# First full version of the two-layer residual kernel: log-space gated scan layer, then a conditioned GRU layer, in hand-synchronised Bass

A Trainium2 kernel in raw Bass, reviewed for correctness before it was run.

## The reference

~~~python
import numpy as np
import jax
import jax.numpy as jnp
def _softmax(x, axis=-1):
    return jax.nn.softmax(x, axis=axis)
def _gelu(x):
    return jax.nn.gelu(x, approximate=True)
def _silu(x):
    return jax.nn.silu(x)
def _sigmoid(x):
    return jax.nn.sigmoid(x)
def _layernorm(x, axis=-1, eps=1e-05):
    m = jnp.mean(x, axis=axis, keepdims=True)
    v = jnp.var(x, axis=axis, keepdims=True)
    return (x - m) / jnp.sqrt(v + eps)
def _scatter_add(tgt, idx, src, axis=0):
    return tgt.at[idx].add(src)
def _segment_sum(src, seg, n):
    return jax.ops.segment_sum(src, seg, n)
kernel_name = 'mk_cond_resid_d2_seqx_r2_5c0246'
def setup_inputs(seed: int=0):
    np.random.seed(seed)
    _w = jnp.asarray
    def _rec_inputs():
        import jax
        import jax.numpy as jnp
        _rk = jax.random.key(seed)
        x = -0.0003929 + 0.9999 * jax.random.normal(jax.random.fold_in(_rk, 1), (64, 128, 512), jnp.float32)
        _lenS = 128 - jax.random.randint(jax.random.fold_in(_rk, 7), (64,), 0, max(1, 128 // 4) + 1, jnp.int32)
        _lenS2 = 128 - jax.random.randint(jax.random.fold_in(_rk, 8), (64,), 0, max(1, 128 // 4) + 1, jnp.int32)
        cond_1024 = 0.00782532 + 1.00527 * jax.random.normal(jax.random.fold_in(_rk, 11), (64, 512), jnp.float32)
        return (x, cond_1024)
    x, cond_1024 = _rec_inputs()
    def _L0_cond_setup():
        import jax, jax.numpy as jnp
        import numpy as np
        EPS = 1e-08
        key = jax.random.key(seed)
        ks = jax.random.split(key, 8)
        B, S, D, H = (8, 1024, 512, 512)
        scale = 1.0 / np.sqrt(D)
        return {'input_seq': jax.random.normal(ks[0], (B, S, D), dtype=jnp.float32), 'initial_hidden': jax.random.normal(ks[1], (B, H), dtype=jnp.float32), 'W_f': jax.random.normal(ks[2], (H, D), dtype=jnp.float32) * scale, 'b_f': jnp.zeros((H,), dtype=jnp.float32), 'W_i': jax.random.normal(ks[3], (H, D), dtype=jnp.float32) * scale, 'b_i': jnp.zeros((H,), dtype=jnp.float32), 'W_h': jax.random.normal(ks[4], (H, D), dtype=jnp.float32) * scale, 'b_h': jnp.zeros((H,), dtype=jnp.float32)}
    _L0_cond_all = _L0_cond_setup()
    _L0_cond_in = {k: v for k, v in _L0_cond_all.items() if k in ('W_f', 'b_f', 'W_i', 'b_i', 'W_h', 'b_h')}
    del _L0_cond_all
    def _L1_cond_setup():
        import jax, jax.numpy as jnp
        import numpy as np
        B, T, D_IN, V_IN, E = (64, 128, 512, 512, 512)
        key = jax.random.key(seed)
        ks = jax.random.split(key, 16)
        s = 0.01
        return {'video': jax.random.normal(ks[0], (B, V_IN), jnp.float32), 'seq': jax.random.normal(ks[1], (B, T, D_IN), jnp.float32), 'W_z': jax.random.normal(ks[2], (D_IN, E), jnp.float32) * s, 'U_z': jax.random.normal(ks[3], (E, E), jnp.float32) * s, 'C_z': jax.random.normal(ks[4], (V_IN, E), jnp.float32) * s, 'b_z': jnp.zeros((E,), jnp.float32), 'W_r': jax.random.normal(ks[5], (D_IN, E), jnp.float32) * s, 'U_r': jax.random.normal(ks[6], (E, E), jnp.float32) * s, 'C_r': jax.random.normal(ks[7], (V_IN, E), jnp.float32) * s, 'b_r': jnp.zeros((E,), jnp.float32), 'W': jax.random.normal(ks[8], (D_IN, E), jnp.float32) * s, 'U': jax.random.normal(ks[9], (E, E), jnp.float32) * s, 'C': jax.random.normal(ks[10], (V_IN, E), jnp.float32) * s, 'b': jnp.zeros((E,), jnp.float32)}
    _L1_cond_all = _L1_cond_setup()
    _L1_cond_in = {k: v for k, v in _L1_cond_all.items() if k in ('W_z', 'U_z', 'C_z', 'b_z', 'W_r', 'U_r', 'C_r', 'b_r', 'W', 'U', 'C', 'b')}
    del _L1_cond_all
    return {'x': x, 'cond_1024': cond_1024, 'L0_cond_W_f': _L0_cond_in['W_f'], 'L0_cond_b_f': _L0_cond_in['b_f'], 'L0_cond_W_i': _L0_cond_in['W_i'], 'L0_cond_b_i': _L0_cond_in['b_i'], 'L0_cond_W_h': _L0_cond_in['W_h'], 'L0_cond_b_h': _L0_cond_in['b_h'], 'L1_cond_W_z': _L1_cond_in['W_z'], 'L1_cond_U_z': _L1_cond_in['U_z'], 'L1_cond_C_z': _L1_cond_in['C_z'], 'L1_cond_b_z': _L1_cond_in['b_z'], 'L1_cond_W_r': _L1_cond_in['W_r'], 'L1_cond_U_r': _L1_cond_in['U_r'], 'L1_cond_C_r': _L1_cond_in['C_r'], 'L1_cond_b_r': _L1_cond_in['b_r'], 'L1_cond_W': _L1_cond_in['W'], 'L1_cond_U': _L1_cond_in['U'], 'L1_cond_C': _L1_cond_in['C'], 'L1_cond_b': _L1_cond_in['b']}
def reference(x, cond_1024, L0_cond_W_f, L0_cond_b_f, L0_cond_W_i, L0_cond_b_i, L0_cond_W_h, L0_cond_b_h, L1_cond_W_z, L1_cond_U_z, L1_cond_C_z, L1_cond_b_z, L1_cond_W_r, L1_cond_U_r, L1_cond_C_r, L1_cond_b_r, L1_cond_W, L1_cond_U, L1_cond_C, L1_cond_b):
    import jax
    import jax.numpy as jnp
    def _L0_cond_ref(input_seq, initial_hidden, W_f, b_f, W_i, b_i, W_h, b_h):
        import jax, jax.numpy as jnp
        import numpy as np
        EPS = 1e-08
        forget_gate = jax.nn.sigmoid(jnp.einsum('bsd,hd->bsh', input_seq, W_f) + b_f)
        input_gate = jax.nn.sigmoid(jnp.einsum('bsd,hd->bsh', input_seq, W_i) + b_i)
        gate_sum = forget_gate + input_gate + EPS
        forget_norm = forget_gate / gate_sum
        input_norm = input_gate / gate_sum
        candidate = jnp.einsum('bsd,hd->bsh', input_seq, W_h) + b_h
        new_info = input_norm * candidate
        log_ret = jnp.log(forget_norm + EPS)
        log_cumprod = jnp.cumsum(log_ret, axis=1)
        B, _, H = log_cumprod.shape
        padded = jnp.concatenate([jnp.zeros((B, 1, H), dtype=log_cumprod.dtype), log_cumprod], axis=1)
        scaling = jnp.exp(log_cumprod[:, -1:, :] - padded[:, :-1, :])
        hidden = jnp.cumsum(scaling * new_info, axis=1)
        hidden = hidden + jnp.exp(log_cumprod) * initial_hidden[:, None, :]
        return hidden
    def _L1_cond_ref(video, seq, W_z, U_z, C_z, b_z, W_r, U_r, C_r, b_r, W, U, C, b):
        import jax, jax.numpy as jnp
        import numpy as np
        B, T, D_IN, V_IN, E = (64, 128, 512, 512, 512)
        vz = video @ C_z + b_z
        vr = video @ C_r + b_r
        vh = video @ C + b
        xz = jnp.einsum('btd,de->bte', seq, W_z)
        xr = jnp.einsum('btd,de->bte', seq, W_r)
        xh = jnp.einsum('btd,de->bte', seq, W)
        def step(h, xs):
            xzt, xrt, xht = xs
            z = jax.nn.sigmoid(xzt + h @ U_z + vz)
            r = jax.nn.sigmoid(xrt + h @ U_r + vr)
            hh = jnp.tanh(xht + r * h @ U + vh)
            h_new = (1.0 - z) * h + z * hh
            return (h_new, h_new)
        h0 = jnp.zeros((seq.shape[0], U.shape[0]), seq.dtype)
        xs = (jnp.swapaxes(xz, 0, 1), jnp.swapaxes(xr, 0, 1), jnp.swapaxes(xh, 0, 1))
        _, out_t = jax.lax.scan(step, h0, xs)
        return jnp.swapaxes(out_t, 0, 1)
    x = x + _L0_cond_ref(x, cond_1024, L0_cond_W_f, L0_cond_b_f, L0_cond_W_i, L0_cond_b_i, L0_cond_W_h, L0_cond_b_h)
    x = x + _L1_cond_ref(cond_1024, x, L1_cond_W_z, L1_cond_U_z, L1_cond_C_z, L1_cond_b_z, L1_cond_W_r, L1_cond_U_r, L1_cond_C_r, L1_cond_b_r, L1_cond_W, L1_cond_U, L1_cond_C, L1_cond_b)
    return x
_drawn_inputs = setup_inputs
def setup_inputs(seed=0):
    import zlib
    import numpy as np
    out = dict(_drawn_inputs(seed))
    spreads = {'L0_cond_b_f': (0.0, 2.0),
     'L0_cond_b_i': (0.0, 2.0),
     'L0_cond_b_h': (0.0, 2.0),
     'L1_cond_b_z': (0.0, 0.8),
     'L1_cond_b_r': (0.0, 2.0),
     'L1_cond_b': (0.0, 0.1)}
    factors = {'L0_cond_W_f': 3.786,
     'L0_cond_W_i': 3.747,
     'L1_cond_W_z': 3.801,
     'L1_cond_U_z': 8.0,
     'L1_cond_C_z': 4.603,
     'L1_cond_W_r': 54.827,
     'L1_cond_U_r': 64.0,
     'L1_cond_C_r': 39.856}
    for name, (base, spread) in spreads.items():
        noise = np.random.default_rng([zlib.crc32(name.encode()), seed]).standard_normal(out[name].shape)
        drawn = base * np.exp(spread * noise) if base else spread * noise
        out[name] = jnp.asarray(drawn.astype(out[name].dtype))
    for name, factor in factors.items():
        out[name] = (out[name] * factor).astype(out[name].dtype)
    return out
~~~

## The kernel

A first version; none has passed the check yet.

The kernel computes both residual layers in one launch. Layer 0 runs in 16 batch chunks: split-precision float32r gate matmuls, the log-space cumulative sum and the masked scan on VectorE, and the result goes to a DRAM scratch in time-major blocks. Layer 1 runs 128 recurrent steps with the state and U held as scaled fp16 high and low parts, while the next block's input projections fill the gaps on TensorE. A small recorder, `Queue`, numbers every tagged instruction and emits only the semaphore waits that an engine has not already passed.

~~~python
from contextlib import ExitStack
import concourse.bass as bass
from concourse import mybir
F32 = mybir.dt.float32
F32R = mybir.dt.float32r
F16 = mybir.dt.float16
I32 = mybir.dt.int32
ALU = mybir.AluOpType
ACT = mybir.ActivationFunctionType
AX = mybir.AxisListType
P = 128
KT = 4
B = 64
T = 128
NCH = 16
BC = B // NCH
TC = T // NCH
EPS = 1e-8
HS = 2.0 ** 14
LOOK = 5
FILL = 18
class Queue:
    def __init__(self):
        self.items = {e: [] for e in ("sync", "scalar", "vector", "tensor", "gpsimd")}
        self.count = {}
        self.mark = {}
        self.passed = {}
    def waits(self, eng, tags):
        need = []
        for tag in tags:
            if tag is None:
                continue
            sem, value = self.mark[tag]
            if self.passed.get((eng, sem), 0) < value:
                self.passed[eng, sem] = value
                need.append((sem, value))
        return need
    def op(self, eng, fn, waits=(), tag=None, sem=None, by=1):
        need = self.waits(eng, waits)
        if tag is not None or sem is not None:
            sem = sem or eng
            self.count[sem] = self.count.get(sem, 0) + by
            if tag is not None:
                assert tag not in self.mark, tag
                self.mark[tag] = (sem, self.count[sem])
        self.items[eng].append((fn, need, sem, by))
    def dma(self, eng, out, in_, sem, tag, waits=()):
        self.op(eng, lambda e: e.dma_start(out, in_), waits, tag, sem, 16)
    def flush(self, eng, e, sems):
        for fn, need, sem, by in self.items[eng]:
            for s, v in need:
                e.wait_ge(sems[s], v)
            ins = fn(e)
            if sem is not None:
                ins.then_inc(sems[sem], by)
def build(nc, x, cond, w1, b1, w2, u2, c2, b2, out):
    ctx = ExitStack()
    with ctx:
        def sb(name, n, dt=F32):
            return ctx.enter_context(nc.sbuf_tensor(name, [P, n], dt))
        q = Queue()
        x1d = nc.dram_tensor("x1_scratch", [NCH, P, NCH, KT * TC * BC], F32, kind="Internal").ap()
        W = sb("W", 2 * 3 * KT * 512, F32R)[:, :].rearrange("p (h g k n) -> p h g k n", h=2, g=3, k=KT)
        XS = sb("XS", 2 * 2 * KT * 512, F32R)[:, :].rearrange("p (s h k n) -> p s h k n", s=2, h=2, k=KT)
        XF = XS.bitcast(F32)
        WF = W.bitcast(F32)
        U = sb("U", 2 * 3 * KT * 512, F16)[:, :].rearrange("p (h g k n) -> p h g k n", h=2, g=3, k=KT)
        raw01 = sb("raw01", 2 * 2048)
        AR = sb("AR", 16640)
        raw = [raw01[:, 0:2048], raw01[:, 2048:4096], AR[:, 12288:14336], AR[:, 14336:16384]]
        x1c = [AR[:, 0:2048], AR[:, 2048:4096]]
        Fb = AR[:, 4096:5120]
        Ib = [AR[:, 5120:6144], AR[:, 6144:7168]]
        Gb = [AR[:, 7168:8192], AR[:, 8192:9216]]
        Eb = AR[:, 9216:10240]
        MK = AR[:, 10240:11264]
        Lb = sb("Lb", 8 * 129)[:, :]
        stage = [AR[:, 12288:14336], AR[:, 14336:16384]]
        XP = [AR[:, 6144 * i:6144 * (i + 1)].rearrange("p (g e n) -> p g e n", g=3, e=KT) for i in range(2)]
        CT = sb("CT", KT * B)[:, :].rearrange("p (k b) -> p k b", k=KT)
        B1 = sb("B1", 12)[:, :].rearrange("p (g e) -> p g e", g=3)
        B2 = sb("B2", 12)[:, :].rearrange("p (g e) -> p g e", g=3)
        V = sb("V", 12 * B)[:, :].rearrange("p (g e b) -> p g e b", g=3, e=KT)
        epsc = sb("epsc", 1)
        am = sb("am", 4)
        ag = sb("ag", 4)
        ee = sb("ee", 4)
        er = sb("er", 4)
        su = sb("su", 4)
        du = sb("du", 4)
        def tiles(name, dt=F32, n=1):
            a = sb(name, n * KT * B, dt)[:, :].rearrange("p (n e b) -> p n e b", n=n, e=KT)
            return [a[:, i] for i in range(n)]
        Hst = tiles("Hst", n=2)
        (hhi,), (hlo,), (rhi,), (rlo,) = (tiles(n, F16) for n in ("hhi", "hlo", "rhi", "rlo"))
        (prer,), (prez,), (preh,) = (tiles(n) for n in ("prer", "prez", "preh"))
        rg, zg, hg = prer, prez, preh
        (rf,), (am1,), (t1,) = (tiles(n) for n in ("rf", "am1", "t1"))
        hn = tiles("hn", n=2)
        ps = [ctx.enter_context(nc.psum_tensor(f"ps{i}", [P, 512], F32)) for i in range(8)]
        q.dma("sync", B1, b1, "d_b1", "b1")
        q.dma("sync", B2, b2, "d_b2", "b2")
        stage_src = [w1[0], w1[1], w1[2], u2[0], u2[1], u2[2], c2[0], c2[1], c2[2], w2[0], w2[1], w2[2]]
        def load_stage(n):
            q.dma("sync", stage[n % 2], stage_src[n], f"d_st{n % 2}", ("stage", n),
                  [("stage_used", n - 2)] if n >= 2 else [])
        def load_x(c):
            q.dma("sync", raw[c % 2], x[c], f"d_raw{c % 2}", ("x", c), [("plus_x", c - 2, 1)] if c >= 2 else [])
        load_stage(0)
        load_x(0)
        load_stage(1)
        q.dma("sync", CT, cond, "d_ct", "cond")
        load_x(1)
        q.op("gpsimd", lambda e: e.memset(MK, 1.0), tag="ones")
        q.op("gpsimd", lambda e: e.memset(MK.rearrange("p (s t) -> p s t", t=T)[:, :, 0:1], 0.0), ["ones"], "mask")
        q.op("gpsimd", lambda e: e.memset(Lb, 0.0), tag="Lzero")
        q.op("vector", lambda e: e.memset(Hst[1], 0.0), tag=("H", -1))
        q.op("vector", lambda e: e.memset(hhi, 0.0), tag=("hhi", -1, 0))
        q.op("vector", lambda e: e.memset(hlo, 0.0), tag=("hlo", -1))
        q.mark["hhi", -1, 1] = q.mark["hhi", -1, 0]
        def split_w(n, g, waits=()):
            s = stage[n % 2].rearrange("p (k n) -> p k n", k=KT)
            q.op("scalar", lambda e: e.activation(W[:, 0, g], s, ACT.Copy), [("stage", n), *waits], ("whi", n))
            q.op("vector", lambda e: e.tensor_tensor(W[:, 1, g], s, WF[:, 0, g], ALU.subtract),
                 [("whi", n), *waits], ("stage_used", n))
        def split_x(c):
            s = raw[c % 2].rearrange("p (k n) -> p k n", k=KT)
            free = [("pe", c - 2)] if c >= 2 else []
            q.op("scalar", lambda e: e.activation(XS[:, c % 2, 0], s, ACT.Copy), [("x", c), *free], ("xhi", c))
            q.op("vector", lambda e: e.tensor_tensor(XS[:, c % 2, 1], s, XF[:, c % 2, 0], ALU.subtract),
                 [("xhi", c), *free], ("xlo", c))
        split_w(0, 0)
        split_x(0)
        load_stage(2)
        split_w(1, 1)
        split_w(2, 2)
        load_stage(3)
        load_stage(4)
        def prepare_u(g):
            n = 3 + g
            s, c = stage[n % 2].rearrange("p (k n) -> p k n", k=KT), slice(g, g + 1)
            bits = ag[:, c].bitcast(I32)
            q.op("vector", lambda e: e.tensor_reduce(am[:, c], stage[n % 2], AX.X, ALU.max, apply_absolute_value=True),
                 [("stage", n)], ("u_max", g))
            q.op("gpsimd", lambda e: e.partition_all_reduce(ag[:, c], am[:, c], P, bass.bass_isa.ReduceOp.max),
                 [("u_max", g)], ("u_all", g))
            q.op("vector", lambda e: e.tensor_scalar(ee[:, c].bitcast(I32), bits, 0x7F800000, None, ALU.bitwise_and),
                 [("u_all", g)], ("u_exp", g))
            q.op("vector", lambda e: e.tensor_scalar(er[:, c], ee[:, c], 2.0 ** -90, None, ALU.max),
                 [("u_exp", g)], ("u_floor", g))
            q.op("vector", lambda e: e.tensor_scalar(du[:, c], er[:, c], 2.0 ** -28, None, ALU.mult),
                 [("u_floor", g)], ("u_down", g))
            q.op("vector", lambda e: e.reciprocal(ee[:, c], er[:, c]), [("u_floor", g)], ("u_rec", g))
            q.op("vector", lambda e: e.tensor_scalar(su[:, c], ee[:, c], 2.0 ** 14, None, ALU.mult),
                 [("u_rec", g)], ("u_up", g))
            q.op("scalar", lambda e: e.activation(U[:, 0, g], s, ACT.Copy, scale=su[:, c]), [("u_up", g)], ("uhi", g))
            q.op("vector", lambda e: e.scalar_tensor_tensor(out=U[:, 1, g], in0=s, scalar=su[:, c], in1=U[:, 0, g],
                                                            op0=ALU.mult, op1=ALU.subtract),
                 [("uhi", g), ("u_up", g)], ("stage_used", n))
            load_stage(n + 2)
        q.op("vector", lambda e: e.memset(epsc[:, :], EPS), tag="epsc")
        bank_free = [None] * 8
        bank_n = [0]
        final = [None]
        def take_bank():
            i = bank_n[0] % 8
            bank_n[0] += 1
            return i
        def mm(o, a, b, start, stop):
            return lambda e: e.matmul(o, a, b, start=start, stop=stop)
        def products(bank, g, e, xs, waits, tag):
            n = 0
            for k in range(KT):
                for wp, xp in ((0, 0), (1, 0), (0, 1)):
                    q.op("tensor", mm(ps[bank][:, :], W[:, wp, g, k, e * P:(e + 1) * P], XS[:, xs, xp, k, :],
                                      n == 0, n == 11), waits if n == 0 else (), tag if n == 11 else None)
                    n += 1
        def pair(c, h):
            par = (2 * c + h) % 2
            I, G = Ib[par], Gb[par]
            hp = (c, h - 1) if h else (c - 1, 1)
            first = c == 0 and h == 0
            prev = None if first else hp
            used = {}
            for a in range(2):
                e = 2 * h + a
                for g in range(3):
                    i = take_bank()
                    used[g, a] = i
                    w = [("xhi", c), ("xlo", c), bank_free[i]]
                    if c == 0:
                        w += [("whi", g), ("stage_used", g)]
                    products(i, g, e, c % 2, w, ("mm", c, e, g) if (e, g) != (3, 2) else ("pe", c))
                    if (e, g) == (3, 2):
                        q.mark["mm", c, e, g] = q.mark["pe", c]
                for g, dst in ((0, Fb), (1, I)):
                    w = [("mm", c, e, g), "b1"]
                    if prev:
                        w.append(("scan_l", *prev) if g == 0 else None)
                    if g == 1 and (2 * c + h) >= 2:
                        w.append(("scan_h", c - 1, h))
                    q.op("scalar", (lambda d, i, g, e: lambda en: en.activation(d, ps[i][:, :], ACT.Sigmoid,
                                                                                 bias=B1[:, g, e:e + 1]))
                         (dst[:, a * 512:(a + 1) * 512], used[g, a], g, e), w, ("sig", c, e, g))
                    bank_free[used[g, a]] = ("sig", c, e, g)
            q.op("vector", lambda e: e.scalar_tensor_tensor(out=G, in0=Fb, scalar=EPS, in1=I, op0=ALU.add, op1=ALU.add),
                 [("sig", c, 2 * h + 1, 1), ("x1", c - 1, 2 * h + 1) if c else None], ("gs", c, h))
            q.op("vector", lambda e: e.scalar_tensor_tensor(out=Fb, in0=G, scalar=EPS, in1=Fb, op0=ALU.mult, op1=ALU.add),
                 [("gs", c, h)], ("fe", c, h))
            for a in range(2):
                e = 2 * h + a
                i = used[2, a]
                q.op("vector", (lambda v, i, e: lambda en: en.scalar_tensor_tensor(
                    out=v, in0=ps[i][:, :], scalar=B1[:, 2, e:e + 1], in1=v, op0=ALU.add, op1=ALU.mult))
                    (I[:, a * 512:(a + 1) * 512], i, e), [("mm", c, e, 2), "b1", ("gs", c, h)], ("ni", c, e))
                bank_free[i] = ("ni", c, e)
            if final[0]:
                final[0]()
            q.op("scalar", lambda e: e.activation(Fb, Fb, ACT.Ln), [("fe", c, h)], ("ln_f", c, h))
            q.op("scalar", lambda e: e.activation(G, G, ACT.Ln), [("fe", c, h), ("gs", c, h)], ("ln_g", c, h))
            for s in range(8):
                z = slice(s * T, (s + 1) * T)
                q.op("vector", (lambda s, z: lambda e: e.tensor_tensor_scan(
                    Lb[:, s * 129 + 1:s * 129 + 129], Fb[:, z], G[:, z], 0.0, ALU.add, ALU.subtract))(s, z),
                    [("ln_f", c, h), ("ln_g", c, h), "Lzero", ("exp_l", *prev) if prev else None],
                    ("scan_l", c, h) if s == 7 else None)
            Ls = Lb.rearrange("p (s t) -> p s t", t=129)
            Gs = G.rearrange("p (s t) -> p s t", t=T)
            q.op("vector", lambda e: e.tensor_tensor(Gs, Ls[:, :, 0:T], Gs, ALU.add), [("scan_l", c, h)], ("arg", c, h))
            for s in range(8):
                q.op("scalar", (lambda s: lambda e: e.activation(
                    G[:, s * T:(s + 1) * T], G[:, s * T:(s + 1) * T], ACT.Exp,
                    bias=Lb[:, s * 129 + 128:s * 129 + 129], scale=-1.0))(s), [("arg", c, h), ("scan_l", c, h)],
                    ("exp_s", c, h) if s == 7 else None)
            Es = Eb.rearrange("p (s t) -> p s t", t=T)
            q.op("scalar", lambda e: e.activation(Es, Ls[:, :, 1:129], ACT.Exp),
                 [("scan_l", c, h), ("x1", prev[0], 2 * prev[1] + 1) if prev else None], ("exp_l", c, h))
            q.op("vector", lambda e: e.tensor_tensor(I, I, G, ALU.mult), [("exp_s", c, h), ("ni", c, 2 * h + 1)],
                 ("s", c, h))
            q.op("vector", lambda e: e.tensor_tensor_scan(G, MK, I, 0.0, ALU.mult, ALU.add), [("s", c, h), "mask"],
                 ("scan_h", c, h))
            E4 = Eb.rearrange("p (e b t) -> p e b t", e=2, b=BC)
            h0 = CT[:, 2 * h:2 * h + 2, BC * c:BC * (c + 1)].unsqueeze(3).to_broadcast([P, 2, BC, T])
            q.op("gpsimd", lambda e: e.tensor_tensor(E4, E4, h0, ALU.mult), [("exp_l", c, h), "cond"], ("h0", c, h))
            xr = raw[c % 2][:, h * 1024:(h + 1) * 1024]
            q.op("gpsimd", lambda e: e.tensor_tensor(Eb, Eb, xr, ALU.add), [("h0", c, h), ("x", c)], ("plus_x", c, h))
            def last():
                for a in range(2):
                    e = 2 * h + a
                    o = x1c[c % 2].rearrange("p (j e t b) -> p e b j t", j=NCH, e=KT, t=TC)[:, e]
                    g = G[:, a * 512:(a + 1) * 512].rearrange("p (b j t) -> p b j t", b=BC, j=NCH)
                    v = Eb[:, a * 512:(a + 1) * 512].rearrange("p (b j t) -> p b j t", b=BC, j=NCH)
                    q.op("vector", (lambda o, g, v: lambda en: en.tensor_tensor(o, g, v, ALU.add))(o, g, v),
                         [("plus_x", c, h), ("scan_h", c, h), ("x1d", c - 2) if c >= 2 else None], ("x1", c, e))
                if h == 1:
                    q.dma("sync", x1d[:, :, c, :].rearrange("j p n -> p j n"),
                          x1c[c % 2].rearrange("p (j n) -> p j n", j=NCH), f"d_x1d{c % 2}", ("x1d", c),
                          [("x1", c, 3), ("x1", c, 1)])
                    if c + 2 < NCH:
                        load_x(c + 2)
            final[0] = last
        for c in range(NCH):
            for h in range(2):
                pair(c, h)
                if h == 0 and c + 1 < NCH:
                    split_x(c + 1)
                if h == 0 and c in (2, 3, 4):
                    prepare_u(c - 2)
        final[0]()
        for g in range(3):
            n = 6 + g
            s = stage[n % 2].rearrange("p (k n) -> p k n", k=KT)
            i = take_bank()
            for e in range(KT):
                for k in range(KT):
                    last = (e, k) == (KT - 1, KT - 1)
                    q.op("tensor", (lambda i, e, k, s: lambda en: en.matmul(
                        ps[i][:, e * B:(e + 1) * B], s[:, k, e * P:(e + 1) * P], CT[:, k, :], start=k == 0,
                        stop=k == KT - 1))(i, e, k, s),
                        [("stage", n), "cond", bank_free[i]], ("stage_used", n) if last else None)
            for e in range(KT):
                q.op("vector", (lambda i, e, g: lambda en: en.tensor_scalar(
                    V[:, g, e], ps[i][:, e * B:(e + 1) * B], B2[:, g, e:e + 1], None, ALU.add))(i, e, g),
                    [("stage_used", n), "b2"], ("v", g) if e == KT - 1 else None)
            bank_free[i] = ("v", g)
            load_stage(n + 2)
        phase1_done = [("x1", NCH - 1, 3), ("exp_l", NCH - 1, 1), ("plus_x", NCH - 1, 1)]
        def load_x1(j):
            w = [("x1d", NCH - 1), ("x1d", NCH - 2)]
            w += [("plus_x", NCH - 1, 1), ("plus_x", NCH - 2, 1)] if j < 2 else []
            w += [("stage_used", 10), ("stage_used", 11)] if 2 <= j < 4 else []
            w += [("out", j - 4)] if j >= 4 else []
            q.dma("sync", raw[j % 4], x1d[j].rearrange("p c n -> p (c n)"), f"d_x1r{j % 4}", ("x1r", j), w)
        def split_x1(j, e):
            s = raw[j % 4].rearrange("p (c e t b) -> p e t c b", c=NCH, e=KT, t=TC)[:, e]
            hi, lo, hf = (v.rearrange("p (t c b) -> p t c b", t=TC, c=NCH)
                          for v in (XS[:, j % 2, 0, e], XS[:, j % 2, 1, e], XF[:, j % 2, 0, e]))
            free = [("pe", NCH - 2 + j)] if j < 2 else [("xp", j - 2)]
            q.op("scalar", lambda en: en.activation(hi, s, ACT.Copy), [("x1r", j), *free], ("x1hi", j, e))
            q.op("vector", lambda en: en.tensor_tensor(lo, s, hf, ALU.subtract), [("x1hi", j, e), *free], ("x1lo", j, e))
        for n in (9, 10, 11):
            split_w(n, n - 9, [("pe", NCH - 1)])
            if n == 9:
                load_stage(11)
        load_x1(0)
        load_x1(1)
        for e in range(KT):
            split_x1(0, e)
        R, C, Z, PB = [0, 1], [2, 3], 4, [5, 6, 7]
        for i in range(5):
            q.mark["bank", i] = q.mark[bank_free[i]]
        pb_free = [bank_free[i] for i in PB]
        pb_n = [0]
        def projection(j):
            todo = []
            for g in (1, 0, 2):
                for e in range(KT):
                    n = 0
                    for k in range(KT):
                        for wp, xp in ((0, 0), (1, 0), (0, 1)):
                            todo.append((j, g, e, k, wp, xp, n))
                            n += 1
            return todo
        def project(item):
            j, g, e, k, wp, xp, n = item
            i = pb_n[0] % 3
            bank = PB[i]
            w = []
            if n == 0:
                w = [pb_free[i]] + [("x1lo", j, kk) for kk in range(KT)] + [("x1hi", j, kk) for kk in range(KT)]
                if j == 0:
                    w += [("whi", 9 + g), ("stage_used", 9 + g)]
            lastp = (g, e, n) == (2, KT - 1, 11)
            tag = (("xp", j) if lastp else ("prj", j, g, e)) if n == 11 else None
            q.op("tensor", mm(ps[bank][:, :], W[:, wp, g, k, e * P:(e + 1) * P], XS[:, j % 2, xp, k, :],
                              n == 0, n == 11), w, tag)
            if n == 11:
                o = XP[j % 2][:, g, e].rearrange("p (t b) -> p t b", t=TC)
                v = V[:, g, e].unsqueeze(1).to_broadcast([P, TC, B])
                w = [tag, ("v", g)] + (phase1_done if j < 2 else [("step", TC * (j - 1) - 1)])
                q.op("vector", lambda en: en.tensor_tensor(o, ps[bank][:, :].rearrange("p (t b) -> p t b", t=TC), v,
                                                           ALU.add), w, ("XP", j, g, e))
                pb_free[i] = ("XP", j, g, e)
                pb_n[0] += 1
        def recurrent(banks, g, hi, lo, hi_tags, lo_tags, free, tags):
            def out_of(e):
                b = banks[e // 2]
                col = (e % 2) * B if banks[0] != banks[1] else e * B
                return ps[b][:, col:col + B]
            opened = set()
            def one(e, k, up, mov, waits=(), stop=False, tag=None):
                b = banks[e // 2]
                start = b not in opened
                opened.add(b)
                w = list(waits) + ([free[e // 2]] if start else [])
                q.op("tensor", lambda en: en.matmul(out_of(e), U[:, up, g, k, e * P:(e + 1) * P], mov[:, k, :],
                                                    start=start, stop=stop, skip_group_check=True), w, tag)
            for e in range(KT):
                for k in (0, 1):
                    for up in (0, 1):
                        one(e, k, up, hi, [hi_tags[0]])
            for half in (0, 1):
                for e in (2 * half, 2 * half + 1):
                    for k in (2, 3):
                        for up in (0, 1):
                            one(e, k, up, hi, [hi_tags[1]])
                for e in (2 * half, 2 * half + 1):
                    for k in range(KT):
                        last = (e % 2, k) == (1, KT - 1)
                        one(e, k, 0, lo, lo_tags, last and (half == 1 or banks[0] != banks[1]),
                            tags[half] if last else None)
        def half(a, h):
            return a[:, 2 * h:2 * h + 2]
        def add_x(t, dst, bank, g, es, col, waits, tag):
            j, tt = divmod(t, TC)
            n = len(es)
            src = ps[bank][:, col:col + n * B].rearrange("p (e b) -> p e b", e=n)
            xx = XP[j % 2][:, g, es[0]:es[0] + n, tt * B:(tt + 1) * B]
            o = dst[:, es[0]:es[0] + n]
            q.op("vector", lambda e: e.scalar_tensor_tensor(out=o, in0=src, scalar=du[:, g:g + 1], in1=xx,
                                                            op0=ALU.mult, op1=ALU.add), waits, tag)
        def step(t, fill):
            j, tt = divmod(t, TC)
            Hp, Hn = Hst[(t + 1) % 2], Hst[t % 2]
            b0 = [("bank", 0), ("bank", 1)] if t == 0 else [("prer", t - 1, 0), ("prer", t - 1, 1)]
            bc = [("bank", 2), ("bank", 3)] if t == 0 else [("preh", t - 1, 0), ("preh", t - 1, 1)]
            bz = [("bank", 4)] * 2 if t == 0 else [("prez", t - 1)] * 2
            hi_t = [("hhi", t - 1, 0), ("hhi", t - 1, 1)]
            xp = [("XP", j, g, KT - 1) for g in (0, 1, 2)]
            recurrent(R, 1, hhi, hlo, hi_t, [("hlo", t - 1)], b0, [("R", t, 0), ("R", t, 1)])
            recurrent([Z, Z], 0, hhi, hlo, hi_t, [("hlo", t - 1)], bz, [None, ("Z", t)])
            n1 = LOOK
            for item in fill[:n1]:
                project(item)
            for h in range(2):
                add_x(t, prer, R[h], 1, [2 * h, 2 * h + 1], 0, [("R", t, h), xp[1]], ("prer", t, h))
                q.op("scalar", (lambda h: lambda e: e.activation(half(rg, h), half(prer, h), ACT.Sigmoid))(h),
                     [("prer", t, h), ("rf", t - 1) if t else None], ("r", t, h))
            for h in range(2):
                q.op("vector", (lambda h: lambda e: e.tensor_tensor(half(rhi, h), half(rg, h), half(Hp, h), ALU.mult))(h),
                     [("r", t, h), ("H", t - 1), ("C", t - 1, 1) if t else None], ("rhi", t, h))
            q.op("vector", lambda e: e.tensor_tensor(rf, rg, Hp, ALU.mult), [("r", t, 1), ("H", t - 1)], ("rf", t))
            q.op("vector", lambda e: e.tensor_tensor(rlo, rf, rhi, ALU.subtract), [("rf", t), ("rhi", t, 1)],
                 ("rlo", t))
            add_x(t, prez, Z, 0, [0, 1, 2, 3], 0, [("Z", t), xp[0]], ("prez", t))
            q.op("scalar", lambda e: e.activation(zg, prez, ACT.Sigmoid), [("prez", t), ("t1", t - 1, 1) if t else None],
                 ("z", t))
            q.op("vector", lambda e: e.scalar_tensor_tensor(out=am1, in0=zg, scalar=1.0, in1=Hp, op0=ALU.subtract,
                                                            op1=ALU.mult), [("z", t), ("H", t - 1)], ("am1", t))
            recurrent(C, 2, rhi, rlo, [("rhi", t, 0), ("rhi", t, 1)], [("rlo", t)], bc, [("C", t, 0), ("C", t, 1)])
            for h in range(2):
                add_x(t, preh, C[h], 2, [2 * h, 2 * h + 1], 0, [("C", t, h), xp[2]], ("preh", t, h))
                q.op("scalar", (lambda h: lambda e: e.activation(half(hg, h), half(preh, h), ACT.Tanh))(h),
                     [("preh", t, h)], ("hh", t, h))
            for h in range(2):
                q.op("vector", (lambda h: lambda e: e.scalar_tensor_tensor(
                    out=half(t1, h), in0=half(hg, h), scalar=HS, in1=half(zg, h), op0=ALU.mult, op1=ALU.mult))(h),
                    [("hh", t, h), ("z", t)], ("t1", t, h))
            for h in range(2):
                q.op("vector", (lambda h: lambda e: e.tensor_tensor(half(hhi, h), half(t1, h), half(am1, h), ALU.add))(h),
                     [("t1", t, h), ("am1", t), ("Z", t)], ("hhi", t, h))
            q.op("vector", lambda e: e.tensor_tensor(Hn, t1, am1, ALU.add),
                 [("t1", t, 1), ("am1", t), ("hn", t - 2) if t >= 2 else None], ("H", t))
            q.op("vector", lambda e: e.tensor_tensor(hlo, Hn, hhi, ALU.subtract), [("H", t), ("hhi", t, 1), ("Z", t)],
                 ("hlo", t))
            q.mark["step", t] = q.mark["preh", t, 1]
            for item in fill[n1:]:
                project(item)
            q.op("scalar", lambda e: e.activation(hn[t % 2], Hn, ACT.Copy, scale=1.0 / HS),
                 [("H", t), ("y", t - 2) if t >= 2 else None], ("hn", t))
            y = raw[j % 4].rearrange("p (c e t b) -> p t e c b", c=NCH, e=KT, t=TC)[:, tt]
            hv = hn[t % 2].rearrange("p e (c b) -> p e c b", c=NCH)
            q.op("gpsimd", lambda e: e.tensor_tensor(y, y, hv, ALU.add),
                 [("hn", t), ("x1r", j), ("x1lo", j, KT - 1), ("x1hi", j, KT - 1)], ("y", t))
            if tt == TC - 1:
                q.dma("sync", out[j], raw[j % 4], f"d_out{j % 4}", ("out", j), [("y", t)])
        for item in projection(0):
            project(item)
        for e in range(KT):
            split_x1(1, e)
        load_x1(2)
        for j in range(NCH):
            todo = projection(j + 1) if j + 1 < NCH else []
            for tt in range(TC):
                step(TC * j + tt, todo[FILL * tt:FILL * (tt + 1)])
                if 2 <= tt < 6 and j + 2 < NCH:
                    split_x1(j + 2, tt - 2)
                if tt == 6 and j + 3 < NCH:
                    load_x1(j + 3)
        ends = [("out", j) for j in range(NCH - 4, NCH)]
        q.op("sync", lambda e: None, ends)
        sems = {s: ctx.enter_context(nc.semaphore(f"s_{s}")) for s in q.count}
        block = ctx.enter_context(nc.Block())
        @block.sync
        def _(e):
            q.flush("sync", e, sems)
        @block.scalar
        def _(e):
            q.flush("scalar", e, sems)
        @block.vector
        def _(e):
            q.flush("vector", e, sems)
        @block.tensor
        def _(e):
            q.flush("tensor", e, sems)
        @block.gpsimd
        def _(e):
            q.flush("gpsimd", e, sems)
def kernel(**inputs):
    import numpy as np
    import concourse.bacc as bacc
    from concourse.bass_utils import run_bass_kernel_spmd as run
    a = {k: np.asarray(v) for k, v in inputs.items()}
    f32 = np.float32
    tile = lambda w: np.ascontiguousarray(w.reshape(KT, P, 512).transpose(1, 0, 2).reshape(P, KT * 512))
    bias = lambda *b: np.ascontiguousarray(np.stack([v.reshape(KT, P) for v in b]).transpose(2, 0, 1))
    arrays = {
        "x": np.ascontiguousarray(a["x"].reshape(NCH, BC, T, KT, P).transpose(0, 4, 3, 1, 2).reshape(NCH, P, 2048)),
        "cond": np.ascontiguousarray(a["cond_1024"].reshape(B, KT, P).transpose(2, 1, 0)),
        "b1": bias(a["L0_cond_b_f"], a["L0_cond_b_i"], a["L0_cond_b_h"]),
        "b2": bias(a["L1_cond_b_z"], a["L1_cond_b_r"], a["L1_cond_b"]),
    }
    for n, k in (("w1f", "L0_cond_W_f"), ("w1i", "L0_cond_W_i"), ("w1h", "L0_cond_W_h")):
        arrays[n] = tile(np.ascontiguousarray(a[k].T))
    for n, k in (("w2z", "W_z"), ("w2r", "W_r"), ("w2h", "W"), ("u2z", "U_z"), ("u2r", "U_r"), ("u2h", "U"),
                 ("c2z", "C_z"), ("c2r", "C_r"), ("c2h", "C")):
        arrays[n] = tile(a["L1_cond_" + k])
    nc = bacc.Bacc("TRN2", target_bir_lowering=False, num_devices=1)
    aps = {n: nc.dram_tensor(f"in_{n}", list(v.shape), F32, kind="ExternalInput").ap() for n, v in arrays.items()}
    out = nc.dram_tensor("out_y", [NCH, P, 2048], F32, kind="ExternalOutput").ap()
    build(nc, aps["x"], aps["cond"], [aps[n] for n in ("w1f", "w1i", "w1h")], aps["b1"],
          [aps[n] for n in ("w2z", "w2r", "w2h")], [aps[n] for n in ("u2z", "u2r", "u2h")],
          [aps[n] for n in ("c2z", "c2r", "c2h")], aps["b2"], out)
    r = run(nc, [{f"in_{n}": v for n, v in arrays.items()}], core_ids=[0])
    y = np.asarray(r.results[0]["out_y"]).reshape(NCH, P, NCH, KT, TC, BC)
    return np.ascontiguousarray(y.transpose(2, 5, 0, 4, 3, 1).reshape(B, T, KT * P))
~~~

## The check

The check is the build for the chip, then a run in the instruction-level simulator with its race detector on. The run must end, and the outputs must be finite and agree with the reference within bounds. The ways it can end:

A. it passes
B. a data race: two accesses to the same memory (SBUF, PSUM or DRAM) that nothing orders, a PSUM bank conflict among them
C. a semaphore race: a wait that different increments can meet, or an increment or clear that is not ordered with a wait and can change what the wait sees
D. deadlock or hang: instructions wait on each other for ever, whether the build finds the cycle, the simulator stops, or the run times out
E. NaN or inf turns up in an output or on the way
F. wrong values: finite, but they differ from the reference by more than the check allows
G. a read of memory that was never written or still holds another tile's data, or an access out of bounds
H. the build refuses the kernel: no space, an operand or instruction that the hardware rules do not allow, or a check of the builder such as low-precision accumulation
I. the chip stops the program with an error

## The review, before the run

**Deadlock.** `waits` looks up `self.mark[tag]` while recording, so every wait names an operation recorded earlier. The recording order is therefore a valid serial order and no cycle is possible. Spot checks of the lookups hold:
- `load_x(c + 2)` is recorded in `last()` before `split_x(c + 2)`.
- `load_stage(11)` is recorded before `split_w(11, 2)`.
- `load_x1(j + 3)` comes after `("out", j - 1)`.

**DMA semaphores.** Each of `d_st`, `d_raw`, `d_x1d`, `d_x1r` and `d_out` has one transfer in flight. The next transfer on a semaphore waits for an instruction that is itself ordered after the previous one. Safe.

**SBUF.** The tensors add up to about 210,300 bytes per partition. The Trainium skill's "SBUF — State Buffer" page leaves about 208 KiB (212,992 bytes), so it fits narrowly.

**Phase overlap in `AR`.**
- `XP[0]` covers `x1c`, `Fb` and `Ib[0]`; `XP[1]` covers `Ib[1]`, `Gb`, `Eb` and `MK`.
- XP writes wait on `phase1_done`. They also wait on a projection matmul that follows `x1r(0)`, which waited for `x1d` 14 and 15, so the scratch DMAs have finished reading `x1c`.
- `raw[2]` and `raw[3]` alias `stage`; `load_x1(2)` waits on `stage_used` 10 and 11. Safe.

**Phase 1 buffers.** `Fb` waits on `scan_l` of the previous pair, `Ib[h]` on `scan_h(c-1,h)`, `Gb[h]` on `x1(c-1,2h+1)`, `Eb` on the previous `x1`, and `Lb` on the previous `exp_l`. VectorE read-after-write pairs carry explicit waits, which the skill's "VectorE: DVE Perf Modes" page requires even on one engine. Column 0 of each `Lb` segment is zeroed, so nothing unwritten is read.

**PSUM.** There are eight one-bank tensors. Phase 1 takes 192 banks in rotation, each guarded by `bank_free`. In `recurrent`, only the first matmul in a bank sets `start`, and later column groups overwrite where the bit is clear. This is the idiom the skill's "PSUM — Partial Sum Buffer" page allows for disjoint columns. Bank reuse waits on `prer`, `prez` or `preh` of step t-1. Safe.

**Layouts.** `x` as (k b t), scratch as [j, p, c, (e t b)], and output as (c e t b) with `transpose(2, 5, 0, 4, 3, 1)` all agree. Gate indices z=0, r=1, h=2 match in `W`, `U`, `V` and `du`.

**Layer 0 numerics.** `fe` is f + eps·gs, so ln(fe) − ln(gs) is the reference's log(f/gs + eps). The exponent Ltot − (Lpad + ln gs) folds in the division. Correct.

**Scaling.** `su` is 2^14/er and `du` is er·2^-28, which cancels `su` times `HS`. Scaled U stays below 2^15 and H at or below 2^14, inside fp16.

**State update: least trusted.** The reference is `h_new = (1.0 - z) * h + z * hh`. The kernel forms
`out=am1, in0=zg, scalar=1.0, in1=Hp, op0=ALU.subtract, op1=ALU.mult`.
The operand order is in0 op0 scalar, then op1 in1. The U residual uses the same order: `op0=ALU.mult, op1=ALU.subtract` gives s·su − Uhi. So `am1 = (z − 1)·h`, the negative of the carried term.

Both consumers then add it: `e.tensor_tensor(half(hhi, h), half(t1, h), half(am1, h), ALU.add)` and `e.tensor_tensor(Hn, t1, am1, ALU.add)`. The result is z·hh − (1 − z)·h. No other sign reverses this: `hn` scales by +1/HS, `t1` by +HS, and the sigmoid takes `prez` unnegated.

Step 0 is right because `Hst[1]` is zero. At step 1 the error is 2(1 − z)·h0. With z = 0.5 and h0 = 0.2 that is 0.2 in an output of order 1, and the wrong state then feeds every later gate. Values stay finite because |H|/HS remains at most 1. The subtraction needs `t1 − am1` in both places.

Remaining doubt lies in builder details, such as `partition_all_reduce` and positional arguments, and in how strictly the race detector treats untagged operations.

A 3%, B 4%, C 1%, D 1%, E 1%, F 84%, G 1%, H 4%, I 1%.

Forecast: F

## The result

The version gave wrong values.

~~~text
output 0 (64, 128, 512): relative error 1.878e-01 (under 2e-2 is asked for); farthest at (33, 127, 369): -0.8277270793914795 for 0.623010516166687
~~~

## The repair

A later version passed the same check. Against the failing version:

~~~diff
--- before.py
+++ after.py
@@ -417,9 +417,9 @@
                     out=half(t1, h), in0=half(hg, h), scalar=HS, in1=half(zg, h), op0=ALU.mult, op1=ALU.mult))(h),
                     [("hh", t, h), ("z", t)], ("t1", t, h))
             for h in range(2):
-                q.op("vector", (lambda h: lambda e: e.tensor_tensor(half(hhi, h), half(t1, h), half(am1, h), ALU.add))(h),
+                q.op("vector", (lambda h: lambda e: e.tensor_tensor(half(hhi, h), half(t1, h), half(am1, h), ALU.subtract))(h),
                      [("t1", t, h), ("am1", t), ("Z", t)], ("hhi", t, h))
-            q.op("vector", lambda e: e.tensor_tensor(Hn, t1, am1, ALU.add),
+            q.op("vector", lambda e: e.tensor_tensor(Hn, t1, am1, ALU.subtract),
                  [("t1", t, 1), ("am1", t), ("hn", t - 2) if t >= 2 else None], ("H", t))
             q.op("vector", lambda e: e.tensor_tensor(hlo, Hn, hhi, ALU.subtract), [("H", t), ("hhi", t, 1), ("Z", t)],
                  ("hlo", t))
~~~

## Why

**The fault.** The GRU update in the reference is `h_new = (1.0 - z) * h + z * hh`. The kernel builds the carried term with `out=am1, in0=zg, scalar=1.0, in1=Hp, op0=ALU.subtract, op1=ALU.mult`. That is (z − 1)·H, the negative of the term wanted. It saves an instruction, because one `scalar_tensor_tensor` does both operations, but the sign must be taken back by whatever uses `am1`.

Neither user takes it back. In the failing version both
- `e.tensor_tensor(half(hhi, h), half(t1, h), half(am1, h), ALU.add)` and
- `e.tensor_tensor(Hn, t1, am1, ALU.add)`

add it. With `t1` equal to HS·z·hh and H equal to HS·h, the new state is HS·(z·hh − (1 − z)·h). The carried part has the wrong sign.

**How the message comes about.** At t = 0 the old state is `Hst[1]`, which is zeroed, so the term vanishes and the state is right. At t = 1 the state is off by 2·(1 − z)·h0. From then on the wrong state enters `Hp`, `rf`, `rhi`, the gates through `hhi` and `hlo`, and the output through `hn`.

Nothing overflows. Both terms are weighted by z and 1 − z, so the size of the state stays at most HS. Hence the values are finite and only the comparison objects.

The printed worst element fits. It is at t = 127, -0.8277270793914795 for 0.623010516166687, a difference of about 1.45. The output is x1 plus h, and x1 does not depend on this update. Two states each within 1 can differ by at most 2. A difference of 1.45 means that they have opposite signs there and that each is at least 0.45 in size. That is what a reversed carry can do.

**The repair.** Only two words change, `ALU.add` to `ALU.subtract` in those two lines. Then t1 − am1 is HS·(z·hh + (1 − z)·h), which is the reference. No wait, tag, buffer or shape changes, so this is a cure of the arithmetic, not a silencing of the check. The later version passed the same check, so whatever else it shares with this one was good enough for that check.

**The two lines do not weigh the same.** `Hn` is the full fp32 state: it feeds `hn`, the next `Hp`, and `hlo`, which is `Hn` minus `hhi`.
- If `hhi` alone were repaired, `hlo` would bring the sum back towards the wrong `Hn` (not run).
- If `Hn` alone were repaired, `hhi` and `hlo` would still sum to about the right state. The difference is at most 2·2^14, inside fp16. But `hlo` would be a large fp16 number instead of a small residual, and the split would lose precision (not run).

Changing both restores the value and the split.

**Not settled.** The evidence does not show at which step the error first left the allowed range, nor whether the `Hn` line alone would have passed.

## On a chip

Yes, it would do the same harm on a chip: nothing in this fault stops the program or raises an error, and the hidden states would be wrong from the second time step on (not run on a chip). This rests on the code, which asks for the wrong sum whatever executes it.

## The review in hindsight

The review was right in both letter and cause. The step that decided it was writing out the operand order of the fused instruction, "So `am1 = (z − 1)·h`, the negative of the carried term", and then reading both consumers' operations against the reference. It fixed the operand order by a second use in the same kernel, the residual of `U`, and it looked for another sign that could cancel the first, in `hn`, `t1` and `prez`. It also predicted finite values, correctly, from the bound on the state.

"The subtraction needs `t1 − am1` in both places" is right, and is what the repair did; it leaves unsaid that the two lines do not weigh the same. `hlo` is computed from `Hn` and `hhi`, so the `Hn` line decides the value that is carried, while the `hhi` line mainly decides how well the fp16 split holds it.

## What to carry to other kernels

When a fused instruction leaves an intermediate negated, such as (z − 1)·h in place of (1 − z)·h, write its sign down and follow it into every consumer; here both consumers had to subtract. Substitute the whole recurrence back symbolically and compare it with the reference, because a convex mix of bounded terms with one sign wrong stays bounded and gives no NaN of its own. A zero initial state hides such a fault in the first step, so work out the second step as well.
